# A change to a kernel

A Trainium2 kernel in raw Bass. Each change is traced through the code before it is run; then its result is given, and at the end why.

## The inputs

From the reference program:

~~~python
kernel_name = 'mk_lm_tower_d2_tok_ids1024_r4_42d55e'
~~~

The reference program's inputs, by name, type and shape:

~~~text
x: int32 [16, 128]
L0_tok_tok_emb: float32 [50257, 256]
L0_tok_pos_emb: float32 [5000, 256]
L0_tok_W_in: float32 [4, 1024, 256]
L0_tok_conv_w: float32 [4, 512, 1, 4]
L0_tok_conv_b: float32 [4, 512]
L0_tok_W_B: float32 [4, 64, 512]
L0_tok_W_C: float32 [4, 512, 64]
L0_tok_D_vec: float32 [4, 512]
L0_tok_W_out: float32 [4, 256, 512]
L0_tok_ln_g: float32 [4, 256]
L0_tok_ln_b: float32 [4, 256]
L0_attn_w_qkv: float32 [256, 3072]
L0_attn_w_out: float32 [1024, 256]
L0_attn_b_out: float32 [256]
L0_ffn_Wq: float32 [256, 256]
L0_ffn_bq: float32 [256]
L0_ffn_Wk: float32 [256, 256]
L0_ffn_bk: float32 [256]
L0_ffn_Wv: float32 [256, 256]
L0_ffn_bv: float32 [256]
L0_ffn_Wo: float32 [256, 256]
L0_ffn_bo: float32 [256]
L0_ffn_gW: float32 [256, 8]
L0_ffn_gb: float32 [8]
L0_ffn_W1: float32 [8, 256, 512]
L0_ffn_b1: float32 [8, 512]
L0_ffn_W2: float32 [8, 512, 256]
L0_ffn_b2: float32 [8, 256]
L0_ffn_ln1_g: float32 [256]
L0_ffn_ln1_b: float32 [256]
L0_ffn_ln2_g: float32 [256]
L0_ffn_ln2_b: float32 [256]
L1_attn_Wqkv: float32 [768, 256]
L1_attn_Wout: float32 [256, 256]
L1_ffn_router_w: float32 [16, 256]
L1_ffn_bias: float32 [16]
L1_ffn_gate_w: float32 [16, 256, 256]
L1_ffn_up_w: float32 [16, 256, 256]
L1_ffn_down_w: float32 [16, 256, 256]
L1_ffn_sh_gate_w: float32 [256, 512]
L1_ffn_sh_up_w: float32 [256, 512]
L1_ffn_sh_down_w: float32 [512, 256]
~~~

## The kernel

This version passes the check below. Parts that the changes do not touch are left out, as marked.

~~~python
from contextlib import ExitStack
import concourse.bass as bass
from concourse import mybir
F32 = mybir.dt.float32
I32 = mybir.dt.int32
F32R = mybir.dt.float32r
BF16 = mybir.dt.bfloat16
U32 = mybir.dt.uint32
ALU = mybir.AluOpType
ACT = mybir.ActivationFunctionType
AX_X = mybir.AxisListType.X
P = 128
SEQS = 16
TOK = 128
D = 256
KD = D // P
GROUPS = 4
TPG = SEQS // GROUPS
GT = TPG * TOK
LAYERS = 4
INNER = 512
KI = INNER // P
STATE = 64
TAPS = 4
DECAY, INP = 0.95, 0.05
EPS = 1e-5
HEADS = 16
BANK = 512
def after(eng, sem, count):
    if isinstance(count, int) and count <= 0:
        return
    eng.wait_ge(sem, count)
def at(i):
    return slice(i, i + 1) if isinstance(i, int) else bass.ds(i, 1)
class Kit:
    def __init__(self, nc, sems):
        self.nc, self.sems, self.mem = nc, sems, ExitStack()
    def sem(self, name):
        return self.sems.enter_context(self.nc.semaphore(name))
    def sb(self, name, shape, dt=F32):
        return self.mem.enter_context(self.nc.sbuf_tensor(name, shape, dt))
    def ps(self, name, shape):
        return self.mem.enter_context(self.nc.psum_tensor(name, shape, F32))
def token_stage(nc, sems, io, res, ident, eps, prefetch):
    k = Kit(nc, sems)
# ... lines 46 to 52 stand in the diff
        w_o = k.sb("w_o", [P, KI, D])
        conv_w = k.sb("conv_w", [P, LAYERS, KI, TAPS])
        conv_b = k.sb("conv_b", [P, LAYERS, KI])
        d_vec = k.sb("d_vec", [P, LAYERS, KI])
        ln_g = k.sb("tok_ln_g", [P, LAYERS, D])
        ln_b = k.sb("tok_ln_b", [P, LAYERS, D])
        gain = k.sb("gain", [P, 2, D])
# ... lines 60 to 66 stand in the diff
        stats = k.sb("tok_stats", [P, TPG, 6])
# ... lines 68 to 76 stand in the diff
            k.sem(n) for n in ("ids_in", "pos_in", "tok_consts_in", "w_in_in", "w_rest_in"))
        gathered = [k.sem("gathered%d" % g) for g in range(GROUPS)]
        xp_full, conv_done, gate_done, u_ready = (k.sem(n) for n in ("xp_full", "conv_done", "gate_done", "u_ready"))
        bu_full, bu_ready, scan_done = (k.sem(n) for n in ("bu_full", "bu_ready", "scan_done"))
# ... lines 81 to 87 stand in the diff
            if isinstance(lay, int) and not 0 <= lay < LAYERS:
                return None
            return lay * GROUPS + grp, lay, grp
        def run(eng, step):
            for g in range(GROUPS):
                step(0, g)
            with eng.Fori(1, LAYERS) as l:
                for g in range(GROUPS):
                    step(l, g)
            step(LAYERS, 0)
            step(LAYERS, 1)
        block = k.mem.enter_context(nc.Block())
        @block.sync
        def _(sp):
            sp.dma_start(ids[:], io["ids"]).then_inc(ids_in, 16)
            sp.dma_start(pos[:], io["pos"]).then_inc(pos_in, 16)
            sp.dma_start(w_in[:], io["w_in"][0]).then_inc(w_in_in, 16)
            sp.dma_start(conv_w[:], io["conv_w"]).then_inc(consts_in, 16)
            sp.dma_start(conv_b[:], io["conv_b"]).then_inc(consts_in, 16)
            sp.dma_start(w_b[:], io["w_b"][0]).then_inc(w_rest_in, 16)
            sp.dma_start(w_c[:], io["w_c"][0]).then_inc(w_rest_in, 16)
            sp.dma_start(w_o[:], io["w_o"][0]).then_inc(w_rest_in, 16)
            sp.dma_start(d_vec[:], io["d_vec"]).then_inc(consts_in, 16)
            sp.dma_start(decay[:], io["decay"]).then_inc(consts_in, 16)
            sp.dma_start(ln_g[:], io["tok_ln_g"].unsqueeze(0).to_broadcast([P, LAYERS, D])).then_inc(consts_in, 16)
            sp.dma_start(ln_b[:], io["tok_ln_b"].unsqueeze(0).to_broadcast([P, LAYERS, D])).then_inc(consts_in, 16)
            for g in range(GROUPS):
# ... lines 115 to 121 stand in the diff
                sp.dma_start(w_c[:], io["w_c"][at(l)].rearrange("l p n -> (l p) n")).then_inc(w_rest_in, 16)
                sp.dma_start(w_o[:], io["w_o"][at(l)].rearrange("l p k n -> (l p) k n")).then_inc(w_rest_in, 16)
        @block.gpsimd
        def _(pool):
            pool.wait_ge(ids_in, 16)
# ... lines 127 to 134 stand in the diff
                    pool.drain()
                    if grp == 0:
                        pool.tensor_copy(gain[:, 0:1, :], ln_g[:, at(lay), :])
                        pool.tensor_copy(gain[:, 1:2, :], ln_b[:, at(lay), :])
                        pool.drain()
                    after(pool, xn_ready, n + 1)
                    pool.tensor_tensor(rows, z[:], gain[:, 0:1, :].to_broadcast([P, TPG, D]), ALU.mult)
                    pool.drain()
                    pool.tensor_tensor(rows, rows, gain[:, 1:2, :].to_broadcast([P, TPG, D]),
                                       ALU.add).then_inc(res_ready, 1)
                if mid:
                    n, lay, grp = mid
# ... lines 147 to 153 stand in the diff
        def _(act):
# ... lines 155 to 163 stand in the diff
                    n = mid[0]
                    after(act, bu_full, n + 1)
                    after(act, scan_done, n)
                    act.activation(bu[:], b_ps[0:STATE, :], ACT.Copy, scale=INP).then_inc(bu_ready, 1)
                if fin and not new:
                    after(act, var_ready, fin[0] + 1)
                    act.activation(std[:], mv[:, :, 1], ACT.Sqrt, bias=eps[:, 0:1]).then_inc(std_ready, 1)
                if new:
                    n, lay, grp = new
# ... lines 173 to 179 stand in the diff
                            act.activation(bu[:], b_ps[0:STATE, :], ACT.Copy, scale=INP).then_inc(bu_ready, 1)
                        after(act, conv_done, n * KI + m + 1)
                        act.activation(u[:, grp % 2, m, :], u[:, grp % 2, m, :], ACT.Silu).then_inc(u_ready, 1)
# ... lines 183 to 195 stand in the diff
                                  ALU.add).then_inc(res_ready, 1)
            dve.wait_ge(consts_in, 16 * CONSTS)
# ... lines 198 to 208 stand in the diff
                    last = dve.scalar_tensor_tensor(acc[:, :, back:], xin[:, :, :TOK - back], w(TAPS - 1 - back),
                                                    acc[:, :, back:], ALU.mult, ALU.add)
                last.then_inc(conv_done, 1)
            def combine(mid, cs):
                n, lay, grp = mid
                for c in cs:
# ... lines 215 to 226 stand in the diff
                        dve.drain()
                        if b == 0:
                            after(dve, res_ready, GROUPS + n)
                        after(dve, d_full, n * 2 + b + 1)
                        dve.tensor_tensor(z[:, 2 * b:2 * b + 2, :], d_ps[:, b, :].rearrange("p (j d) -> p j d", j=2),
                                          res[:, grp * TPG + 2 * b:grp * TPG + 2 * b + 2, :],
                                          ALU.add).then_inc(z_done, 1)
                    dve.drain()
                    for j in range(TPG):
                        dve.bn_stats(stats[:, j, :], z[:, j, :])
                    dve.drain()
                    for j in range(TPG):
                        last = dve.bn_aggr(mv[:, j, :], stats[:, j, :])
                    last.then_inc(var_ready, 1)
                if mid:
                    n = mid[0]
                    dve.drain()
                    after(dve, bu_ready, n + 1)
                    dve.tensor_tensor_scan(state[:], decay[:], bu[:], 0.0, ALU.mult, ALU.add).then_inc(scan_done, 1)
                if new:
                    conv(new, 1)
                if fin:
                    dve.drain()
                    n, lay, grp = fin
                    after(dve, std_ready, n + 1)
                    dve.reciprocal(rstd[:], std[:])
                    dve.drain()
                    for j in range(TPG):
                        last = dve.tensor_scalar(z[:, j, :], z[:, j, :], mv[:, j, 0:1], rstd[:, j:j + 1],
                                                 ALU.subtract, ALU.mult)
                    last.then_inc(xn_ready, 1)
                if mid:
                    combine(mid, (0, 1))
                if new:
                    conv(new, 2)
                if mid:
# ... lines 263 to 291 stand in the diff
                for c in cs:
                    after(pe, comb_done, n * KI + c - 1)
                    pe.matmul(c_ps[:, c % 2, :], w_c[:, c * P:(c + 1) * P], state[:], start=True,
                              stop=True).then_inc(c_full, 1)
            def step(l, g):
                new, mid, fin = unit(l, g, 0), unit(l, g, 1), unit(l, g, 2)
                if new:
                    project_in(new, 0)
                    project_in(new, KI + 0)
                if mid:
# ... lines 302 to 308 stand in the diff
                    last.then_inc(bu_full, 1)
                if new:
                    project_in(new, 1)
                    project_in(new, KI + 1)
                if mid:
                    after(pe, scan_done, mid[0] + 1)
                    mix(mid, (0, 1))
                if new:
                    project_in(new, 2)
                    project_in(new, KI + 2)
                if mid:
                    mix(mid, (2, 3))
                if new:
# ... lines 322 to 329 stand in the diff
                        after(pe, z_done, (n - 1) * 2 + b + 1)
# ... lines 331 to 337 stand in the diff
def attention_stage(nc, sems, io, res, ident, eps, name, hd, w_qkv, w_out, weights_in, weights_count,
                    rope=None, qkv_bias=None, out_bias=None, mask_dram=None, onto=None, prefetch=None):
    k = Kit(nc, sems)
    inner = HEADS * hd
    pad = 64 if hd == 64 else 32
    half = hd // 2
    hpc = P // pad
    nch = HEADS // hpc
    no = inner // P
    qk_slices = 2 * inner // BANK
    vw = min(inner, BANK)
    v_slices = inner // vw
    nq = qk_slices + v_slices
    hps = 2 * HEADS // qk_slices
# ... lines 352 to 377 left out
    def ring_count(ring, s, phase, i):
        if isinstance(s, int):
# ... lines 380 to 383 left out
        return before + 1 + sum(1 for p, _ in ring[:n] if not isinstance(s, int) or 0 <= s - BACK[p] < SEQS)
    with k.mem:
        xs = k.sb(name + "xs", [P, D])
        xT = k.sb(name + "xT", [P, KD, TOK])
        qk = k.sb(name + "qk", [P, 2, 2 * HEADS, pad])
        vals = k.sb(name + "vals", [P, UNROLL, HEADS, hd + 1])
        qkT = k.sb(name + "qkT", [P, 2, nch, TOK])
        probs = k.sb(name + "probs", [P, 2, HEADS, TOK])
        pT = k.sb(name + "pT", [P, HEADS, TOK])
        heads = k.sb(name + "heads", [P, 2, HEADS, hd])
        oT = k.sb(name + "oT", [P, no, TOK])
# ... lines 395 to 405 left out
        if qkv_bias is not None:
            bias = k.sb(name + "bias", [P, 3 * inner])
        if out_bias is not None:
            bias_o = k.sb(name + "bias_o", [P, D])
            part = k.sb(name + "part", [P, D])
        if mask_dram is not None:
            mask = k.sb(name + "mask", [P, TOK])
            mask_b = k.sb(name + "mask_b", [P, hb, TOK], BF16)
            ident_b = k.sb(name + "ident_b", [P, P], BF16)
        q_ps = k.ps(name + "q_ps", [P, 2, BANK])
        tr_ps = k.ps(name + "tr_ps", [P, 2, BANK])
        s_ps = k.ps(name + "s_ps", [P, 2, BANK])
        av_ps = k.ps(name + "av_ps", [P, 2, BANK])
        S = lambda n: k.sem(name + n)
# ... lines 420 to 425 left out
        n_consts = 3 * bool(rope) + (qkv_bias is not None) + (out_bias is not None) + (mask_dram is not None)
        qk_done = qk_ready if rope else qk_taken
        v_on_dve = qkv_bias is not None
        def tile(s, back):
            t = s - back
            return None if isinstance(s, int) and not 0 <= t < SEQS else t
# ... lines 432 to 439 left out
        block = k.mem.enter_context(nc.Block())
        @block.sync
        def _(sp):
# ... lines 443 to 446 left out
            if qkv_bias is not None:
                sp.dma_start(bias[:], qkv_bias.to_broadcast([P, 3 * inner])).then_inc(consts_in, 16)
            if out_bias is not None:
                sp.dma_start(bias_o[:], out_bias.to_broadcast([P, D])).then_inc(consts_in, 16)
            if mask_dram is not None:
                sp.dma_start(mask[:], mask_dram).then_inc(consts_in, 16)
            if prefetch is not None:
# ... lines 454 to 460 left out
        def place(ring, s, j, phase, i):
            return (ring_count(ring, s if isinstance(s, int) else UNROLL + j, phase, i) - 1) % 2
# ... lines 463 to 465 left out
        def _(pool):
            pool.memset(vals[:, :, :, hd:hd + 1], 1.0)
            pool.memset(qk[:], 0.0).then_inc(set_up, 1)
            def step(s, j):
                t = tile(s, 0)
                if t is not None and rope:
                    for i in range(qk_slices):
# ... lines 473 to 475 left out
                        pool.tensor_tensor(out, out, turned[:, i % 2].rearrange("p h a d -> p h (a d)"),
                                           ALU.add).then_inc(qk_ready, 1)
            run(pool, step)
        @block.scalar
        def _(act):
            def copy_back(s, j, phase, i, out, width):
                at_ = ring_count(TR, s, phase, i)
                after(act, tr_full, at_)
                act.activation(out, tr_ps[:, place(TR, s, j, phase, i), 0:width],
                               ACT.Copy).then_inc(tr_taken, 1)
# ... lines 486 to 488 left out
            def step(s, j):
                for what, i in ACT_ORDER:
                    t = tile(s, BACK[{"v": "q", "exp": "s"}.get(what, what)])
                    if t is None:
                        continue
                    if what == "v" and not v_on_dve:
                        after(act, q_full, t * nq + qk_slices + i + 1)
                        act.activation(vals[:, j % UNROLL, i * vh:(i + 1) * vh, 0:hd],
                                       q_ps[:, (qk_slices + i) % 2, 0:vw].rearrange("p (h d) -> p h d", d=hd),
                                       ACT.Copy).then_inc(v_taken, 1)
# ... lines 499 to 502 left out
                    if what == "qk":
                        flat = qkT[:].rearrange("p a c t -> p (a c t)")
                        copy_back(s, j, "qk", i, flat[:, i * BANK:(i + 1) * BANK], BANK)
                    if what == "probs":
                        copy_back(s, j, "probs", i, pT[:, i * hb:(i + 1) * hb, :].rearrange("p h t -> p (h t)"), BANK)
                    if what == "out":
                        w = min(4, no) * TOK
                        copy_back(s, j, "out", i, oT[:, 4 * i:4 * i + min(4, no), :].rearrange("p c t -> p (c t)"), w)
                    if what == "norm":
                        copy_back(s, j, "norm", 0, xT[:].rearrange("p c t -> p (c t)"), KD * TOK)
            run(act, step)
        @block.vector
        def _(dve):
            dve.wait_ge(consts_in, 16 * n_consts)
            dve.wait_ge(set_up, 1)
            def rotate(t, j, i):
                x = q_ps[:, i % 2, :].rearrange("p (h a d) -> p h a d", h=hps, a=2)
                out = qk_view(t, j, i * hps, hps).rearrange("p h (a d) -> p h a d", a=2)
                wide = lambda c: c[:].unsqueeze(1).to_broadcast([P, hps, half])
                both = cos[:].unsqueeze(1).unsqueeze(1).to_broadcast([P, hps, 2, half])
# ... lines 523 to 527 left out
            if mask_dram is not None:
                dve.tensor_copy(mask_b[:], mask[:].unsqueeze(1).to_broadcast([P, hb, TOK]))
# ... lines 530 to 538 left out
            def slice_qk(t, s, j, i):
# ... lines 540 to 542 left out
                else:
                    dve.tensor_tensor(qk_view(t, j, i * hps, hps),
                                      q_ps[:, i % 2, :].rearrange("p (h d) -> p h d", d=hd),
                                      bias[:, i * BANK:(i + 1) * BANK].rearrange("p (h d) -> p h d", d=hd),
                                      ALU.add).then_inc(qk_taken, 1)
            def slice_v(t, s, j, i):
                if v_on_dve:
                    after(dve, q_full, t * nq + qk_slices + i + 1)
                    dve.tensor_tensor(
# ... lines 552 to 554 left out
                        ALU.add).then_inc(v_taken, 1)
            def softmax_in(t, s, j, b):
# ... lines 557 to 561 left out
                dve.tensor_tensor(rows, sc, top[:].unsqueeze(2).to_broadcast([P, hb, TOK]),
                                  ALU.subtract).then_inc(s_taken, 1)
            def heads_out(t, s, j, b):
# ... lines 565 to 568 left out
                to, share = heads[:, (j - 2) % 2], rsum[:].unsqueeze(2).to_broadcast([P, hav, hd])
# ... lines 570 to 575 left out
            def project_out(t, s, j, i):
                row = res[:, at(t), :].rearrange("p o d -> p (o d)")
                if onto is not None:
                    src = onto[:, at(t), :].rearrange("p o d -> p (o d)")
                    dve.tensor_scalar(src, row, mv[:, at(t), 0], rstd[:, at(t)], ALU.subtract, ALU.mult)
# ... lines 581 to 583 left out
                if out_bias is not None:
                    dve.tensor_tensor(part[:], o, bias_o[:], ALU.add).then_inc(av_taken, 1)
                    dve.drain()
                    dve.tensor_tensor(row, row, part[:], ALU.add)
                else:
                    dve.tensor_tensor(row, row, o, ALU.add).then_inc(av_taken, 1)
            def norm_next(t, s, j, i):
                row = res[:, at(t), :].rearrange("p o d -> p (o d)")
                if not isinstance(s, int) or s >= 0:
                    after(dve, tr_full, ring_count(TR, s - 1, "norm", 0))
                dve.tensor_scalar(xs[:], row, mv[:, at(t), 0], rstd[:, at(t)],
                                  ALU.subtract, ALU.mult).then_inc(xs_ready, 1)
            WORK = {"q": (slice_qk, "q"), "v": (slice_v, "q"), "s": (softmax_in, "s"), "av": (heads_out, "av"),
                    "proj": (project_out, "proj"), "xs": (norm_next, "norm")}
            def step(s, j):
                for what, i in DVE_ORDER:
                    work, kind = WORK[what]
                    t = tile(s, BACK[kind])
                    if t is not None:
# ... lines 603 to 606 left out
        def _(pe):
            pe.wait_ge(set_up, 1)
            pe.wait_ge(weights_in, weights_count)
            if mask_dram is not None:
                pe.wait_ge(mask_set, 1)
            def turn(s, j, phase, i, blocks):
                at_ = ring_count(TR, s, phase, i)
                after(pe, tr_taken, at_ - 2)
                for n, blk in enumerate(blocks):
                    last = pe.transpose(tr_ps[:, place(TR, s, j, phase, i), n * TOK:(n + 1) * TOK],
                                        blk, ident[:])
                last.then_inc(tr_full, 1)
            def project(t, s, j, i):
# ... lines 620 to 626 left out
                width = BANK if i < qk_slices else vw
                for kc in range(KD):
# ... lines 629 to 682 left out
def load_expert(sp, io, name, store, e, par, biased):
    w_up, w_dn, b_up, w_in = store
    up, dn = io[name + "up"][at(e)], io[name + "dn"][at(e)]
    chunks = dn.shape[2]
    sp.dma_start(w_up[:, par], up.rearrange("e p k n -> (e p) k n")).then_inc(w_in[par], 16)
    sp.dma_start(w_dn[:, par, 0:chunks], dn.rearrange("e p k n -> (e p) k n")).then_inc(w_in[par], 16)
    if biased:
        b = io[name + "b_up"][at(e)]
        sp.dma_start(b_up[:, par], b.rearrange("e p c -> (e p) c")).then_inc(w_in[par], 16)
def experts_stage(nc, sems, io, res, ident, eps, name, n_exp, n_routed, chunks, gated, acc, store, out=None):
    k = Kit(nc, sems)
    E, R = n_exp, n_routed
    w_up, w_dn, b_up, w_in = store
    NUP = 4
    UNITS = E * GROUPS
    with k.mem:
        x_hi = k.sb(name + "x_hi", [P, KD, SEQS * TOK], F32R)
        x_lo = k.sb(name + "x_lo", [P, KD, SEQS * TOK], F32R)
# ... lines 701 to 704 left out
        zero = k.sb(name + "zero", [P, 1])
# ... lines 706 to 740 left out
        S = lambda n: k.sem(name + n)
        consts_in = S("consts_in")
        var_ready, std_ready, xn_ready, x_ready = S("var_ready"), S("std_ready"), S("xn_ready"), S("x_ready")
        t_full, xT_ready, r_full = S("t_full"), S("xT_ready"), S("r_full")
# ... lines 745 to 747 left out
        w_split, r_split, x_lo_ready = [S("w_split_even"), S("w_split_odd")], S("r_split"), S("x_lo_ready")
# ... lines 749 to 774 left out
        def _(sp):
            sp.dma_start(router[:], io[name + "router"]).then_inc(consts_in, 16)
            sp.dma_start(r_bias[:], io[name + "r_bias"].to_broadcast([P, R])).then_inc(consts_in, 16)
            sp.dma_start(lt[:], io["lt%d" % lt.shape[1]]).then_inc(consts_in, 16)
            if not gated:
                sp.dma_start(b_dn[:], io[name + "b_dn"]).then_inc(consts_in, 16)
                for n, key in enumerate(("ln1_g", "ln1_b", "ln2_g", "ln2_b")):
                    sp.dma_start(ln[:, n, :], io[name + key].to_broadcast([P, D])).then_inc(consts_in, 16)
            with sp.Fori(1, E // 2) as i:
                for par in range(2):
                    sp.wait_ge(w_split[par], i)
                    load_expert(sp, io, name, store, i * 2 + par, par, not gated)
            if out is not None:
                for g in range(GROUPS):
                    sp.wait_ge(acc_done, 2 * (UNITS - GROUPS + g + 1))
                    sp.dma_start(out.rearrange("(t p) d -> p t d", p=P)[:, g * TPG:(g + 1) * TPG, :],
                                 acc[:, g * TPG:(g + 1) * TPG, :]).then_inc(stored, 16)
                sp.wait_ge(stored, 16 * GROUPS)
# ... lines 793 to 795 left out
        def _(pool):
            def split(e, par):
                pair = 0 if isinstance(e, int) else e - par
                pool.drain()
                pool.wait_ge(w_in[par], pair * (PER_EXPERT // 2) + PER_EXPERT)
# ... lines 801 to 808 left out
                pool.tensor_tensor(dn_lo[:, par], w_dn[:, par, 0:chunks], dn_hi[:, par].bitcast(F32),
                                   ALU.subtract).then_inc(w_split[par], 1)
            pool.memset(zero[:], 0.0)
            split(0, 0)
            if not gated:
                pool.wait_ge(consts_in, 16 * n_consts)
                for g in range(GROUPS):
# ... lines 816 to 820 left out
                    pool.tensor_tensor(rows, rows, scaled(1), ALU.add).then_inc(x_ready, 1)
# ... lines 822 to 825 left out
            if not gated:
                for g in range(GROUPS):
# ... lines 828 to 832 left out
                    pool.tensor_tensor(xn[:], xn[:], scaled(3), ALU.add)
                    pool.drain()
                    pool.tensor_tensor(rows, rows, xn[:], ALU.add).then_inc(x_ready, 1)
        @block.scalar
        def _(act):
            act.wait_ge(consts_in, 16 * n_consts)
            for g in range(GROUPS):
                act.wait_ge(var_ready, g + 1)
                act.activation(std[:], mv[:, :, 1], ACT.Sqrt, bias=eps[:, 0:1]).then_inc(std_ready, 1)
                for kc in range(KD):
                    act.wait_ge(t_full, g * KD + kc + 1)
                    act.activation(x_hi[:, kc, g * GT:(g + 1) * GT], up_ps[:, kc, :], ACT.Copy).then_inc(xT_ready, 1)
            if gated:
# ... lines 846 to 851 left out
            def step(n, e, par, g):
                if e is None:
                    return
                for f in range(chunks):
                    if gated:
                        after(act, up_full, n * 4 + 2 * f + 1)
                        after(act, prod_ready, (n - 1) * chunks + f + 1)
                        act.activation(silu[:, f, :], up_ps[:, 2 * f, :], ACT.Silu).then_inc(silu_ready, 1)
# ... lines 860 to 865 left out
                if gated:
                    for f in range(chunks):
                        after(act, prod_ready, n * chunks + f + 1)
                        act.activation(h_hi[:, g % 2, f, :], h[:, f, :], ACT.Copy).then_inc(h_hi_ready, 1)
            run(act, step)
            if not gated:
                for g in range(GROUPS):
                    act.wait_ge(wT_full, g + 1)
                    act.activation(wT[:, g * GT:(g + 1) * GT], up_ps[0:E, g, :], ACT.Copy).then_inc(wT_ready, 1)
                for g in range(GROUPS):
# ... lines 876 to 878 left out
        def _(dve):
            dve.wait_ge(consts_in, 16 * n_consts)
            def norm(g, var, stdr, xnr, xn_free, count):
# ... lines 882 to 893 left out
                for j in range(TPG):
                    last = dve.tensor_scalar(xn[:, j, :], rows[:, j, :], mv[:, j, 0:1], rstd[:, j:j + 1],
                                             ALU.subtract, ALU.mult)
                last.then_inc(xnr, 1)
            def ranks(values, out_rank, tri, groups, n):
# ... lines 899 to 901 left out
                other = values.unsqueeze(2).to_broadcast(shape)
                own = values.unsqueeze(3).to_broadcast(shape)
# ... lines 904 to 907 left out
                dve.tensor_tensor(e4, e4, tri[:].unsqueeze(1).to_broadcast(shape), ALU.mult)
                dve.drain()
                dve.tensor_tensor(g4, g4, e4, ALU.add)
                dve.drain()
                dve.tensor_reduce(out_rank, g4, AX_X, ALU.add)
                dve.drain()
            def wide(t, n):
                return t.unsqueeze(2).to_broadcast([P, SEQS, n])
            dve.tensor_copy(r_hi[:], router[:])
            dve.drain()
            dve.tensor_tensor(r_lo[:], router[:], r_hi[:].bitcast(F32), ALU.subtract).then_inc(r_split, 1)
            def low_part(g):
                for kc in range(KD):
                    there = slice(g * GT, (g + 1) * GT)
                    dve.wait_ge(xT_ready, g * KD + kc + 1)
                    dve.tensor_tensor(x_lo[:, kc, there], up_ps[:, kc, :], x_hi[:, kc, there].bitcast(F32),
                                      ALU.subtract).then_inc(x_lo_ready, 1)
            for g in range(GROUPS):
                norm(g, var_ready, std_ready, xn_ready, t_full if gated else x_ready, g * KD if gated else g)
                if g:
                    low_part(g - 1)
            low_part(GROUPS - 1)
            dve.drain()
            if gated:
# ... lines 932 to 936 left out
                dve.tensor_tensor(choice[:], score[:], r_bias[:].unsqueeze(1).to_broadcast([P, SEQS, R]), ALU.add)
# ... lines 938 to 942 left out
                dve.tensor_reduce(group[:].rearrange("p t g -> p (t g)"), q_rank, AX_X, ALU.add)
# ... lines 944 to 946 left out
                dve.tensor_scalar(g_rank[:], group[:], -1.0, None, ALU.add)
                keep = lambda t: t[:].rearrange("p t g -> p (t g)").unsqueeze(2).to_broadcast([P, SEQS * 4, 4])
                dve.tensor_tensor(quads, quads, keep(group), ALU.mult)
                dve.drain()
                dve.tensor_tensor(quads, quads, keep(g_rank), ALU.add)
# ... lines 952 to 955 left out
                fourth = best[:, :, 3].unsqueeze(2).to_broadcast([P, SEQS, R])
# ... lines 957 to 959 left out
                dve.tensor_reduce(total[:], above[:], AX_X, ALU.add)
                flat = lambda x: x[:].rearrange("p t r -> p (t r)")
                dve.tensor_tensor_scan(flat(rank), flat(going), flat(level), 0.0, ALU.mult, ALU.add)
                dve.drain()
                dve.tensor_tensor(rank[:], rank[:], wide(total[:], R), ALU.add)
# ... lines 965 to 967 left out
                dve.tensor_tensor(above[:], above[:], level[:], ALU.add)
# ... lines 969 to 971 left out
                dve.tensor_reduce(total[:], choice[:], AX_X, ALU.add)
                dve.drain()
                dve.tensor_scalar(total[:], total[:], 1e-20, None, ALU.add)
# ... lines 975 to 979 left out
            else:
                dve.wait_ge(r_full, 1)
                dve.tensor_tensor(score[:], up_ps[:, 2, 0:SEQS * R].rearrange("p (t r) -> p t r", r=R),
                                  r_bias[:].unsqueeze(1).to_broadcast([P, SEQS, R]), ALU.add)
# ... lines 984 to 986 left out
                dve.tensor_tensor(score[:], score[:], wide(total[:], R), ALU.subtract).then_inc(score_in, 1)
                dve.wait_ge(score_out, 1)
                dve.tensor_reduce(total[:], score[:], AX_X, ALU.add)
# ... lines 990 to 996 left out
            def step(n, e, par, g):
                if gated and e is not None:
# ... lines 999 to 1004 left out
                if e is not None:
                    for f in range(chunks):
                        after(dve, h_hi_ready, n * chunks + f + 1)
                        dve.tensor_tensor(h_lo[:, g % 2, f, :], h[:, f, :], h_hi[:, g % 2, f, :].bitcast(F32),
                                          ALU.subtract).then_inc(h_ready, 1)
                prev = before(n, e, par, g)
                if prev:
                    m, pe_, ppar, pg = prev
                    dve.drain()
                    for b in range(2):
                        after(dve, dn_full, m * 2 + b + 1)
                        for j in range(2):
                            t = pg * TPG + 2 * b + j
                            last = dve.scalar_tensor_tensor(
                                acc[:, t, :], dn_ps[:, 2 * (pg % 2) + b, j * D:(j + 1) * D], weight[:, t, at(pe_)],
                                acc[:, t, :], ALU.mult, ALU.add)
                        last.then_inc(acc_done, 1)
            run(dve, step)
            if not gated:
                for b in range(SEQS // 2):
# ... lines 1025 to 1027 left out
                    dve.tensor_tensor(rows, rows, dn_ps[:, b % 4, :].rearrange("p (j d) -> p j d", j=2),
                                      ALU.add).then_inc(bias_done, 1)
                for g in range(GROUPS):
                    norm(g, var2_ready, std2_ready, xn2_ready, x_ready, GROUPS + g)
        @block.tensor
        def _(pe):
# ... lines 1034 to 1040 left out
            for g in range(GROUPS):
                pe.wait_ge(xn_ready if gated else x_ready, g + 1)
                for kc in range(KD):
                    after(pe, x_lo_ready, (g - 1) * KD + kc + 1)
                    for j in range(TPG):
                        src = xn[:, j, kc * P:(kc + 1) * P] if gated else acc[:, g * TPG + j, kc * P:(kc + 1) * P]
                        last = pe.transpose(up_ps[:, kc, j * TOK:(j + 1) * TOK], src, ident[:])
                    last.then_inc(t_full, 1)
            pe.wait_ge(x_lo_ready, GROUPS * KD)
            pe.wait_ge(r_split, 1)
            for t in range(SEQS):
                last = product(up_ps[:, 2, t * R:(t + 1) * R], KD, lambda kc, x: (x_hi, x_lo)[x][
                    :, kc, t * TOK:(t + 1) * TOK], lambda kc, r: (r_hi, r_lo)[r][:, kc, :])
            last.then_inc(r_full, 1)
            pe.wait_ge(score_out if gated else score_in, 1)
            def step(n, e, par, g):
                if e is not None:
                    pe.wait_ge(w_split[par], 1 if isinstance(n, int) else i_of(e, par) + 1)
                    for c in range(NUP):
                        if gated:
# ... lines 1061 to 1063 left out
                        product(up_ps[:, c, :], KD, lambda kc, w: (up_hi, up_lo)[w][:, par, kc, c * P:(c + 1) * P],
                                lambda kc, x: (x_hi, x_lo)[x][:, kc, g * GT:(g + 1) * GT]).then_inc(up_full, 1)
                prev = before(n, e, par, g)
                if prev:
                    m, pe_, ppar, pg = prev
                    after(pe, h_ready, m * chunks + chunks)
                    for b in range(2):
                        after(pe, acc_done, (m - 2) * 2 + b + 1)
                        for j in range(2):
                            t = 2 * b + j
                            last = product(dn_ps[:, 2 * (pg % 2) + b, j * D:(j + 1) * D], chunks,
                                           lambda f, x: (h_hi, h_lo)[x][:, pg % 2, f, t * TOK:(t + 1) * TOK],
# ... lines 1076 to 1078 left out
            if not gated:
                pe.wait_ge(weights_ready, 1)
                for g in range(GROUPS):
                    for j in range(TPG):
                        t = g * TPG + j
                        last = pe.transpose(up_ps[0:E, g, j * TOK:(j + 1) * TOK], weight[:, t, :], ident[:])
                    last.then_inc(wT_full, 1)
                pe.wait_ge(wT_ready, GROUPS)
                pe.wait_ge(acc_done, 2 * UNITS)
                for b in range(SEQS // 2):
                    after(pe, bias_done, b - 3)
                    for j in range(2):
                        t = 2 * b + j
                        last = pe.matmul(dn_ps[:, b % 4, j * D:(j + 1) * D], wT[:, t * TOK:(t + 1) * TOK],
                                         b_dn[:], start=True, stop=True)
                    last.then_inc(bias_full, 1)
def build(nc, io, out):
    with ExitStack() as sems:
        res = sems.enter_context(nc.sbuf_tensor("res", [P, SEQS, D], F32))
        ident = sems.enter_context(nc.sbuf_tensor("ident", [P, P], F32))
        eps = sems.enter_context(nc.sbuf_tensor("eps", [P, 1], F32))
        ident_in = sems.enter_context(nc.semaphore("ident_in"))
        eps_set = sems.enter_context(nc.semaphore("eps_set"))
        with nc.Block() as block:
            @block.sync
            def _(sp):
                sp.dma_start(ident[:], io["ident"]).then_inc(ident_in, 16)
                sp.wait_ge(ident_in, 16)
            @block.vector
# ... lines 1108 to 1118 stand in the diff
            keep = first if name == "a0_" else sems
            w[name] = (keep.enter_context(nc.sbuf_tensor(name + "w_qkv", [P, KD, 3 * HEADS * hd], F32)),
                       keep.enter_context(nc.sbuf_tensor(name + "w_out", [P, HEADS * hd // P, D], F32)),
                       sems.enter_context(nc.semaphore(name + "weights_in")), 32)
        def load_attention(sp):
            for name in heads_dim:
                sp.dma_start(w[name][0][:], io[name + "w_qkv"]).then_inc(w[name][2], 16)
                sp.dma_start(w[name][1][:], io[name + "w_out"]).then_inc(w[name][2], 16)
        def first_experts(name, biased):
            def load(sp):
                for e in range(2):
                    load_expert(sp, io, name, store[name], e, e, biased)
            return load
        token_stage(nc, sems, io, res, ident, eps, load_attention)
# ... lines 1133 to 1138 stand in the diff
                            prefetch=first_experts("m0_", True))
            experts_stage(nc, sems, io, res, ident, eps, "m0_", 8, 8, 4, False, mixed, store["m0_"])
        attention_stage(nc, sems, io, res, ident, eps, "a1_", 16, *w["a1_"],
                        rope=(io["cos16"], io["sin16"], io["nsin16"]), mask_dram=io["mask"],
                        prefetch=first_experts("m1_", False))
        experts_stage(nc, sems, io, res, ident, eps, "m1_", 18, 16, 2, True, res, store["m1_"], out=out)
def kernel(**inputs):
    import numpy as np
    import concourse.bacc as bacc
    from concourse.bass_utils import run_bass_kernel_spmd
    a = {n: np.asarray(v) for n, v in inputs.items()}
    def rows(w):
        *lead, kk, n = w.shape
        return np.moveaxis(w.reshape(*lead, kk // P, P, n), -3, -2)
    def cols(v):
# ... lines 1154 to 1161 left out
    t = {"ids": a["x"].T, "emb": a["L0_tok_tok_emb"], "pos": a["L0_tok_pos_emb"][:TOK]}
    t["w_in"] = rows(a["L0_tok_W_in"].transpose(0, 2, 1))
    t["w_b"] = rows(a["L0_tok_W_B"].transpose(0, 2, 1))
    t["w_c"] = a["L0_tok_W_C"].transpose(0, 2, 1)
    t["w_o"] = rows(a["L0_tok_W_out"].transpose(0, 2, 1))
    t["conv_w"] = np.moveaxis(a["L0_tok_conv_w"][:, :, 0, :].reshape(LAYERS, KI, P, TAPS), 2, 0)
    t["conv_b"] = cols(a["L0_tok_conv_b"])
    t["d_vec"] = cols(a["L0_tok_D_vec"])
    t["tok_ln_g"], t["tok_ln_b"] = a["L0_tok_ln_g"], a["L0_tok_ln_b"]
    decay = np.full((STATE, GT), DECAY, np.float32)
    decay[:, ::TOK] = 0.0
    t["decay"] = decay
    t["ident"] = np.eye(P, dtype=np.float32)
    t["cos64"], t["sin64"] = rope(TOK, 32)
    t["cos16"], t["sin16"] = rope(TOK, 8)
    t["nsin64"], t["nsin16"] = -t["sin64"], -t["sin16"]
    i = np.arange(TOK)
# ... lines 1179 to 1195 left out
    for n in ("ln1_g", "ln1_b", "ln2_g", "ln2_b"):
        t["m0_" + n] = a["L0_ffn_" + n][None]
# ... lines 1198 to 1205 left out
    gate = experts(a["L1_ffn_gate_w"], a["L1_ffn_sh_gate_w"]).reshape(18, D, 2, P)
    up = experts(a["L1_ffn_up_w"], a["L1_ffn_sh_up_w"]).reshape(18, D, 2, P)
    t["m1_up"] = rows(np.stack([gate, up], 3).reshape(18, D, 4 * P))
# ... lines 1209 to 1214 left out
    out = nc.dram_tensor("out_0", (SEQS * TOK, D), F32, kind="ExternalOutput").ap()
    build(nc, io, out)
    r = run_bass_kernel_spmd(nc, [arrays], core_ids=[0])
    return r.results[0]["out_0"].reshape(SEQS, TOK, D)
~~~

## The check

Each version is built for the chip and then run in the instruction-level simulator with its race detector on. The run must end, and the outputs must be finite and agree with the reference within bounds. A version can fail by a data race, a semaphore race, a deadlock, NaN or inf, wrong values, a read of memory that it has not written, or a refusal by the build. The simulator fills memory that was never written with NaN and refuses most reads of bytes that still belong to an earlier tile. The race detector takes semaphore waits and drains, with what follows from them, as order. Queue order serves between TensorE's matmuls and transposes, except in the row-tile case below; on another engine it does not order a compute instruction's write after an earlier compute instruction's read, whatever the distance. It also counts as data races, when nothing orders them, two engines on one PSUM bank and 32-partition quadrant, reads included; two matmuls from different row tiles of one tiling mode into one bank and quadrant; and two Pool instructions in which different Q7 cores both read or both write the same 16 partitions, the cores being counted from each operand's start partition. A wait on an engine's compute instruction covers its earlier compute instructions. Most reads of SBUF or PSUM bytes last written under another tensor's name are refused, padding included.

## Change 1, to the kernel above

~~~diff
--- before.py
+++ after.py
@@ -46,7 +46,11 @@
     with k.mem:
         ids = k.sb("ids", [P, SEQS], I32)
         pos = k.sb("pos", [P, D])
-        xT = k.sb("tok_xT", [P, KD, SEQS * TOK])
+        x_hi = k.sb("tok_x_hi", [P, KD, SEQS * TOK], F32R)
+        x_lo = k.sb("tok_x_lo", [P, KD, SEQS * TOK], F32R)
+        w_hi = k.sb("w_in_hi", [P, KD, 2 * INNER], F32R)
+        w_lo = k.sb("w_in_lo", [P, KD, 2 * INNER], F32R)
+        zero = k.sb("tok_zero", [P, 1])
         w_in = k.sb("w_in", [P, KD, 2 * INNER])
         w_b = k.sb("w_b", [P, KI, STATE])
         w_c = k.sb("w_c", [STATE, INNER])
@@ -60,7 +64,6 @@
         decay = k.sb("decay", [STATE, GT])
         u = k.sb("u", [P, 2, KI, GT])
         gate = k.sb("gate", [P, 2, KI, GT])
-        y = k.sb("y", [P, 2, KI, GT])
         bu = k.sb("bu", [STATE, GT])
         state = k.sb("state", [STATE, GT])
         z = k.sb("tok_z", [P, TPG, D])
@@ -68,9 +71,9 @@
         mv = k.sb("tok_mv", [P, TPG, 2])
         std = k.sb("tok_std", [P, TPG])
         rstd = k.sb("tok_rstd", [P, TPG])
-        xp_ps = k.ps("xp_ps", [P, 2, BANK])
-        b_ps = k.ps("b_ps", [P, BANK])
+        xp_ps = k.ps("xp_ps", [P, 3, BANK])
         c_ps = k.ps("c_ps", [P, 2, BANK])
+        b_ps = c_ps[:, 0, :]
         d_ps = k.ps("d_ps", [P, 2, BANK])
         t_ps = k.ps("t_ps", [P, BANK])
         ids_in, pos_in, consts_in, w_in_in, w_rest_in = (
@@ -81,7 +84,8 @@
         c_full, comb_done, y_ready = (k.sem(n) for n in ("c_full", "comb_done", "y_ready"))
         d_full, z_done, var_ready, std_ready, xn_ready = (
             k.sem(n) for n in ("d_full", "z_done", "tok_var_ready", "tok_std_ready", "tok_xn_ready"))
-        res_ready, t_full, xT_ready = (k.sem(n) for n in ("res_ready", "tok_t_full", "tok_xT_ready"))
+        res_ready, t_full = (k.sem(n) for n in ("res_ready", "tok_t_full"))
+        x_hi_ready, x_lo_ready, w_split = (k.sem(n) for n in ("tok_x_hi_ready", "tok_x_lo_ready", "w_in_split"))
         CONSTS = 6
         def unit(l, g, back):
             lay, grp = l + (g - back) // GROUPS, (g - back) % GROUPS
@@ -115,7 +119,7 @@
                 sp.wait_ge(gathered[g], 16 * TPG)
             prefetch(sp)
             with sp.Fori(1, LAYERS) as l:
-                sp.wait_ge(xp_full, l * GROUPS * 2 * KI)
+                sp.wait_ge(w_split, l * 2 * KI)
                 sp.dma_start(w_in[:], io["w_in"][at(l)].rearrange("l p k n -> (l p) k n")).then_inc(w_in_in, 16)
                 sp.wait_ge(d_full, l * GROUPS * 2)
                 sp.dma_start(w_b[:], io["w_b"][at(l)].rearrange("l p k n -> (l p) k n")).then_inc(w_rest_in, 16)
@@ -127,8 +131,23 @@
             for t in range(SEQS):
                 pool.indirect_dma_start(res[:, t, :], None, io["emb"], bass.IndirectOffsetOnAxis(
                     ap=ids[:, t:t + 1].bitcast(U32), axis=0)).then_inc(gathered[t // TPG], 16)
+            def split_w_in(l):
+                for m in range(KI):
+                    for c in (m, KI + m):
+                        cols = slice(c * P, (c + 1) * P)
+                        pool.drain()
+                        after(pool, xp_full, (l * GROUPS - 1) * 2 * KI + 2 * m + 1 + c // KI)
+                        after(pool, w_in_in, (l + 1) * 16)
+                        pool.tensor_tensor(w_hi[:, :, cols], w_in[:, :, cols],
+                                           zero[:].unsqueeze(1).to_broadcast([P, KD, P]), ALU.add)
+                        pool.drain()
+                        pool.tensor_tensor(w_lo[:, :, cols], w_in[:, :, cols], w_hi[:, :, cols].bitcast(F32),
+                                           ALU.subtract).then_inc(w_split, 1)
+            pool.memset(zero[:], 0.0)
             def step(l, g):
                 fin, mid = unit(l, g, 2), unit(l, g, 1)
+                if g == 0 and not isinstance(l, int):
+                    split_w_in(l)
                 if fin:
                     n, lay, grp = fin
                     rows = res[:, grp * TPG:(grp + 1) * TPG, :]
@@ -147,7 +166,7 @@
                     after(pool, gate_done, n * KI + KI)
                     for c in range(KI):
                         after(pool, comb_done, n * KI + c + 1)
-                        pool.tensor_tensor(y[:, grp % 2, c, :], y[:, grp % 2, c, :], gate[:, grp % 2, c, :],
+                        pool.tensor_tensor(u[:, grp % 2, c, :], u[:, grp % 2, c, :], gate[:, grp % 2, c, :],
                                            ALU.mult).then_inc(y_ready, 1)
             run(pool, step)
         @block.scalar
@@ -155,9 +174,9 @@
             def turn_back(n, grp):
                 for kc in range(KD):
                     after(act, t_full, n * KD + kc + 1)
-                    act.activation(xT[:, kc, grp * GT:(grp + 1) * GT], t_ps[:], ACT.Copy).then_inc(xT_ready, 1)
-            for g in range(GROUPS):
-                turn_back(g, g)
+                    act.activation(x_hi[:, kc, grp * GT:(grp + 1) * GT], t_ps[:], ACT.Copy).then_inc(x_hi_ready, 1)
+            for n in range(2):
+                turn_back(n, n)
             def step(l, g):
                 new, mid, fin = unit(l, g, 0), unit(l, g, 1), unit(l, g, 2)
                 if mid and not new:
@@ -173,7 +192,7 @@
                     after(act, y_ready, (n - 2) * KI + KI)
                     for m in range(KI):
                         after(act, xp_full, n * 2 * KI + 2 * m + 2)
-                        act.activation(gate[:, grp % 2, m, :], xp_ps[:, 1, :], ACT.Silu).then_inc(gate_done, 1)
+                        act.activation(gate[:, grp % 2, m, :], xp_ps[:, 2, :], ACT.Silu).then_inc(gate_done, 1)
                         if m == 0 and mid:
                             after(act, bu_full, mid[0] + 1)
                             after(act, scan_done, mid[0])
@@ -183,13 +202,27 @@
                         if m == 0 and fin:
                             after(act, var_ready, fin[0] + 1)
                             act.activation(std[:], mv[:, :, 1], ACT.Sqrt, bias=eps[:, 0:1]).then_inc(std_ready, 1)
-                if fin:
-                    turn_back(fin[0] + GROUPS, fin[2])
+                if new:
+                    turn_back(new[0] + 2, (g + 2) % GROUPS)
             run(act, step)
         @block.vector
         def _(dve):
+            dve.wait_ge(w_in_in, 16)
+            dve.tensor_copy(w_hi[:], w_in[:])
+            dve.drain()
+            dve.tensor_tensor(w_lo[:], w_in[:], w_hi[:].bitcast(F32), ALU.subtract).then_inc(w_split, 2 * KI)
             dve.wait_ge(pos_in, 16)
+            def low_part(n, grp, kc):
+                there = slice(grp * GT, (grp + 1) * GT)
+                dve.drain()
+                after(dve, x_hi_ready, n * KD + kc + 1)
+                dve.tensor_tensor(x_lo[:, kc, there], t_ps[:], x_hi[:, kc, there].bitcast(F32),
+                                  ALU.subtract).then_inc(x_lo_ready, 1)
             for g in range(GROUPS):
+                if g == 2:
+                    for n in range(2):
+                        for kc in range(KD):
+                            low_part(n, n, kc)
                 dve.wait_ge(gathered[g], 16 * TPG)
                 rows = res[:, g * TPG:(g + 1) * TPG, :]
                 dve.tensor_tensor(rows, rows, pos[:].unsqueeze(1).to_broadcast([P, TPG, D]),
@@ -198,11 +231,13 @@
             def conv(new, m):
                 dve.drain()
                 n, lay, grp = new
+                if m == 0:
+                    after(dve, d_full, (n - 2) * 2 + 2)
                 after(dve, xp_full, n * 2 * KI + 2 * m + 1)
                 acc = u[:, grp % 2, m, :].rearrange("p (s t) -> p s t", s=TPG)
-                xin = xp_ps[:, 0, :].rearrange("p (s t) -> p s t", s=TPG)
+                xin = xp_ps[:, m % 2, :].rearrange("p (s t) -> p s t", s=TPG)
                 w = lambda tap: conv_w[:, at(lay), m, tap]
-                dve.tensor_scalar(u[:, grp % 2, m, :], xp_ps[:, 0, :], w(TAPS - 1), conv_b[:, at(lay), m],
+                dve.tensor_scalar(u[:, grp % 2, m, :], xp_ps[:, m % 2, :], w(TAPS - 1), conv_b[:, at(lay), m],
                                   ALU.mult, ALU.add)
                 for back in range(1, TAPS):
                     dve.drain()
@@ -215,12 +250,14 @@
                     dve.drain()
                     after(dve, u_ready, n * KI + KI)
                     after(dve, c_full, n * KI + c + 1)
-                    dve.scalar_tensor_tensor(y[:, grp % 2, c, :], u[:, grp % 2, c, :], d_vec[:, at(lay), c],
+                    dve.scalar_tensor_tensor(u[:, grp % 2, c, :], u[:, grp % 2, c, :], d_vec[:, at(lay), c],
                                              c_ps[:, c % 2, :], ALU.mult, ALU.add).then_inc(comb_done, 1)
             def step(l, g):
                 new, mid, fin = unit(l, g, 0), unit(l, g, 1), unit(l, g, 2)
                 if new:
                     conv(new, 0)
+                    if mid:
+                        low_part(new[0] + 1, (g + 1) % GROUPS, 1)
                 if fin:
                     n, lay, grp = fin
                     for b in range(2):
@@ -263,29 +300,35 @@
                     combine(mid, (2, 3))
                 if new:
                     conv(new, 3)
+                    low_part(new[0] + 2, (g + 2) % GROUPS, 0)
             run(dve, step)
         @block.tensor
         def _(pe):
             def turn(n, grp, kc):
                 after(pe, res_ready, n + 1)
-                after(pe, xT_ready, n * KD + kc)
+                after(pe, x_lo_ready, n * KD + kc)
                 for j in range(TPG):
                     last = pe.transpose(t_ps[:, j * TOK:(j + 1) * TOK],
                                         res[:, grp * TPG + j, kc * P:(kc + 1) * P], ident[:])
                 last.then_inc(t_full, 1)
-            for g in range(GROUPS):
+            for n in range(2):
                 for kc in range(KD):
-                    turn(g, g, kc)
+                    turn(n, n, kc)
             def project_in(new, m):
                 n, lay, grp = new
                 if m == 0:
-                    after(pe, w_in_in, (lay + 1) * 16)
-                    after(pe, xT_ready, (n + 1) * KD)
+                    after(pe, x_lo_ready, (n + 1) * KD)
                 gated = m >= KI
-                after(pe, gate_done if gated else conv_done, n * KI + m % KI)
+                after(pe, w_split, lay * 2 * KI + 2 * (m % KI) + 1 + int(gated))
+                if gated:
+                    after(pe, gate_done, n * KI + m % KI)
+                else:
+                    after(pe, conv_done, n * KI + m - 1)
+                bank = xp_ps[:, 2 if gated else m % 2, :]
                 for kc in range(KD):
-                    last = pe.matmul(xp_ps[:, int(gated), :], w_in[:, kc, m * P:(m + 1) * P],
-                                     xT[:, kc, grp * GT:(grp + 1) * GT], start=(kc == 0), stop=(kc == KD - 1))
+                    for w, x in ((w_hi, x_hi), (w_hi, x_lo), (w_lo, x_hi)):
+                        last = pe.matmul(bank, w[:, kc, m * P:(m + 1) * P], x[:, kc, grp * GT:(grp + 1) * GT],
+                                         start=(kc == 0 and w is w_hi and x is x_hi), stop=(kc == KD - 1 and w is w_lo))
                 last.then_inc(xp_full, 1)
             def mix(mid, cs):
                 n, lay, grp = mid
@@ -302,7 +345,7 @@
                     n, lay, grp = mid
                     after(pe, w_rest_in, (lay + 1) * 48)
                     after(pe, u_ready, n * KI + KI)
-                    after(pe, bu_ready, n)
+                    after(pe, comb_done, (n - 1) * KI + 3)
                     for c in range(KI):
                         last = pe.matmul(b_ps[0:STATE, :], w_b[:, c, :], u[:, grp % 2, c, :],
                                          start=(c == 0), stop=(c == KI - 1))
@@ -322,8 +365,8 @@
                     project_in(new, 3)
                     project_in(new, KI + 3)
                 for b in range(2):
-                    if fin:
-                        turn(fin[0] + GROUPS, fin[2], b)
+                    if new:
+                        turn(new[0] + 2, (g + 2) % GROUPS, b)
                     if mid:
                         n, lay, grp = mid
                         after(pe, y_ready, n * KI + KI)
@@ -331,7 +374,7 @@
                         for j in (2 * b, 2 * b + 1):
                             for c in range(KI):
                                 last = pe.matmul(d_ps[:, b, (j % 2) * D:(j % 2 + 1) * D],
-                                                 y[:, grp % 2, c, j * TOK:(j + 1) * TOK], w_o[:, c, :],
+                                                 u[:, grp % 2, c, j * TOK:(j + 1) * TOK], w_o[:, c, :],
                                                  start=(c == 0), stop=(c == KI - 1))
                         last.then_inc(d_full, 1)
             run(pe, step)
@@ -1108,11 +1151,6 @@
             def _(dve):
                 dve.memset(eps[:], EPS).then_inc(eps_set, 1)
                 dve.wait_ge(eps_set, 1)
-        w_up = sems.enter_context(nc.sbuf_tensor("w_up", [P, 2, KD, 4 * P], F32))
-        w_dn = sems.enter_context(nc.sbuf_tensor("w_dn", [P, 2, 4, D], F32))
-        b_up = sems.enter_context(nc.sbuf_tensor("b_up", [P, 2, 4], F32))
-        store = {n: (w_up, w_dn, b_up, [sems.enter_context(nc.semaphore(n + "w_in_even")),
-                                        sems.enter_context(nc.semaphore(n + "w_in_odd"))]) for n in ("m0_", "m1_")}
         heads_dim = {"f0_": 16, "a1_": 16, "a0_": 64}
         w, first = {}, ExitStack()
         for name, hd in heads_dim.items():
@@ -1133,6 +1171,11 @@
         attention_stage(nc, sems, io, res, ident, eps, "a0_", 64, *w["a0_"],
                         rope=(io["cos64"], io["sin64"], io["nsin64"]), out_bias=io["a0_b_out"])
         first.close()
+        w_up = sems.enter_context(nc.sbuf_tensor("w_up", [P, 2, KD, 4 * P], F32))
+        w_dn = sems.enter_context(nc.sbuf_tensor("w_dn", [P, 2, 4, D], F32))
+        b_up = sems.enter_context(nc.sbuf_tensor("b_up", [P, 2, 4], F32))
+        store = {n: (w_up, w_dn, b_up, [sems.enter_context(nc.semaphore(n + "w_in_even")),
+                                        sems.enter_context(nc.semaphore(n + "w_in_odd"))]) for n in ("m0_", "m1_")}
         with nc.sbuf_tensor("mixed", [P, SEQS, D], F32) as mixed:
             attention_stage(nc, sems, io, res, ident, eps, "f0_", 16, *w["f0_"],
                             qkv_bias=io["f0_b_qkv"], out_bias=io["f0_b_out"], onto=mixed,
~~~

### Trace

**1. Hunks in order.**
- Buffers: xT becomes x_hi and x_lo (F32R). w_hi, w_lo and zero are added, and y goes.
- PSUM: xp_ps grows to 3 banks, and b_ps becomes c_ps bank 0.
- Semaphores: xT_ready goes. x_hi_ready, x_lo_ready and w_split arrive.
- SP: the w_in reload waits on w_split.
- Pool: split_w_in runs at g==0 of layers 1 to 3, and the y product is done in place in u.
- ACT: turn_back writes x_hi. Two prologue turns, then unit new+2 each step. Gate reads xp bank 2.
- DVE: splits layer 0's w_in. Adds low_part, a d_full wait in conv, xp bank m%2, and an in-place combine.
- PE: turns run two units ahead. project_in has three products per kc. The bu wait changes, and d reads u.
- build: the expert store is allocated after `first.close()`.

**2. Space and names.** Token stage: x adds 16384 B per partition, w_hi and w_lo add 16384, zero adds 4. y frees 2·4·512·4 = 16384, and the store moved out frees 8192+8192+32. Net is −28 B before padding. PSUM is 3+2+2+1 = 8 banks, as before (2+1+2+2+1). `store` is used only by first_experts' closure and experts_stage, both called after its new place. The a0 call has no prefetch. a0's weights are the last allocated, so closing `first` frees the top. Space and names close.

**3. Layer 0 split.** DVE waits `w_in_in, 16`, copies w_in to w_hi, drains, subtracts into w_lo, and increments w_split by 8. Is an increment of 8 legal? The Trainium skill's overview lists compute increments as by 1; its PSUM and TensorE pages set no such limit. The Bass text says they "can" increment by 1 and shows no refusal. This remains a small doubt. PE's layer 0 waits run 1 to 8, all met at once.

**4. w_in reload.** SP at l=1 waits 8, after both DVE reads of w_in. At l=2 it waits 16, after all eight Pool subtractions of layer 1. Each subtraction follows its add with a drain. Pool waits `(l + 1) * 16`, which is 32 at l=1, and only one DMA is in flight on this semaphore. Closed.

**5. Overwriting w_hi and w_lo.** At l=1, m=0, Pool waits xp_full 24+1 = 25 for chunk 0 and 26 for chunk KI+0. At m=3 these are 31 and 32. PE emits 0, KI+0, 1, KI+1 and so on, so unit 3's chunk m is count 24+2m+1 and its gate one more. Each column block is rewritten after its last read. PE's layer 1 waits are 8+2m+1+gated, the order in which Pool increments. Pool increments follow DVE's 8 through xp_full, so no wait has two possible sources. zero is written by memset before the first step and drained. Its view [P,1,1] broadcasts to [P,KD,P].

**6. t_ps rotation.** Prologue: turns (0,0),(0,1),(1,0),(1,1) need res_ready 1 and 2, which DVE gives at g=0,1 before the low parts placed at g==2.
- x_lo_ready then reaches 4.
- Unit 0 step: turn(2,0) waits 4, ACT gives x_hi_ready 5, low_part(2,0) gives 5, turn(2,1) waits 5.
- Unit 1 step: low_part(2,1) waits x_hi_ready 6 and gives 6. turn(3,0) waits 6.

Order is PE, ACT, DVE, PE, so no two engines share the bank.

**7. Can turns two ahead see old residuals?** Turn of unit n waits res_ready n+1. With four initial increments, that is fin unit n−4, the fin of the same step (new−2). At new=4, turn(6) needs 7, so fin 2 is done. Last: new=15, turn(17) needs 18, so fin 13, which Pool performs in step(3,3). Units 16 and 17 are turned uselessly, but low_part(16,1) and (17,0) supply the waits (35 for turn(17,1)). Nothing waits for low_part(17,1).

**8. Does a cycle arise at a layer edge?** Pool at step(1,0) splits before fin 2. The split needs unit 3's projections, which PE issues in step(0,3) before its turns. Those need conv and gate of unit 3, gated by d_full 4 and y_ready 8, units of earlier steps. PE step(0,3) needs y_ready of mid 2, which Pool gave before the split. PE's unit 4 projections then follow the split. Fin 2 follows xn_ready from DVE step(1,0), whose conv 0 needs only that projection. In one step DVE reaches low_part(new+2,0) last; it needs turn 0, then Pool fin, then xn_ready earlier on DVE. ACT supplies std_ready before its turn_back. No cycle.

**9. xp banks.** u chunk m uses bank m%2, last read by chunk m−2. `n * KI + m - 1` counts chunk m−2 done. For n=1, m=0 it is 3: chunk 2 of unit 0. Gate has bank 2 alone and waits `n * KI + m % KI`. x_lo_ready (n+1)·2 covers both halves of x: low_part(n,1) is in DVE step n−1. Only the first matmul has start, and only the last w_lo one has stop. The lost lo·lo term is tiny.

**10. b_ps in c_ps bank 0.** The bu matmul for n waits comb_done 4(n−1)+3, so combine c=2, the bank's last reader, is done; c=3 uses bank 1. For n=0 the count is −1 and is skipped. ACT's earlier read of bu precedes scan, scan_done, mix, c_full and that comb_done, so dropping the bu_ready wait loses nothing. Mix c=0 overwrites bu only after `scan_done, mid[0] + 1`, which follows bu_ready.

**11. u as y.** Combine c writes u after c_full n·4+c+1. PE increments it after all four bu matmuls read u, and the TensorE page says matmuls complete in program order. The Silu is covered by u_ready. Pool multiplies after comb_done, and d reads after y_ready n·4+4. Conv of unit n+2 waits d_full 2n+2 at m=0, and later chunks follow on DVE. For units 0 and 1 the count is not positive and no earlier reader exists.

**12. x_hi and x_lo reuse.** ACT rewrites a group after t_full of unit n, which follows PE's reads of unit n−4 and DVE's low parts through x_lo_ready 2n. DVE writes x_lo after that ACT write. x_hi and x_lo are both written before project_in's wait passes. low_part's operands, one PSUM and one SBUF, suit VectorE.

**13. Weighing.** No race, starvation or stale read was found. The riskiest new access is combine and product in place in u, closed by `after(dve, d_full, (n - 2) * 2 + 2)` and the c_full wait. Remaining doubts are the increment of 8 and unseen builder rules. The forecast is a pass.

Verdict before the run: it passes the check (chance of passing: 83 in 100).

### Result

The version passed the check.

## Why change 1 passed

A near version deadlocked:

~~~text
DeadlockException: Deadlock detected!
simulate(): machine quiescent with 7 timeline(s) still parked — deadlock:
  The program has branches, so an instruction said to be still to come may never run.
  Core 0: PL is stuck at I-412 (TensorTensor, kernel.py:141): w_in_in (Sem108) is 64 and must be >= 80. Everything found on this core that adds to it has run; SP I-110 (DMACopy, kernel.py:123) is the last in program order.
  Core 0: DVE is stuck at I-1851 (EventSemaphore, just before kernel.py:268): res_ready (Sem129) is 18 and must be >= 19. PL I-284 (TensorTensor, kernel.py:160) adds 1 on each pass of its loop, and PL is stuck in that loop at I-412; 5 more instructions would add to it.
[cut]
~~~

From that version to this one:

~~~diff
--- before.py
+++ after.py
@@ -132,11 +132,11 @@
                 pool.indirect_dma_start(res[:, t, :], None, io["emb"], bass.IndirectOffsetOnAxis(
                     ap=ids[:, t:t + 1].bitcast(U32), axis=0)).then_inc(gathered[t // TPG], 16)
-            def split_w_in(s):
+            def split_w_in(l):
                 for m in range(KI):
                     for c in (m, KI + m):
                         cols = slice(c * P, (c + 1) * P)
                         pool.drain()
-                        after(pool, xp_full, s * 2 * KI + 2 * m + 1 + c // KI)
-                        after(pool, w_in_in, (s + 1) * 4 + 16)
+                        after(pool, xp_full, (l * GROUPS - 1) * 2 * KI + 2 * m + 1 + c // KI)
+                        after(pool, w_in_in, (l + 1) * 16)
                         pool.tensor_tensor(w_hi[:, :, cols], w_in[:, :, cols],
                                            zero[:].unsqueeze(1).to_broadcast([P, KD, P]), ALU.add)
@@ -147,4 +147,6 @@
             def step(l, g):
                 fin, mid = unit(l, g, 2), unit(l, g, 1)
+                if g == 0 and not isinstance(l, int):
+                    split_w_in(l)
                 if fin:
                     n, lay, grp = fin
@@ -167,6 +169,4 @@
                         pool.tensor_tensor(u[:, grp % 2, c, :], u[:, grp % 2, c, :], gate[:, grp % 2, c, :],
                                            ALU.mult).then_inc(y_ready, 1)
-                if g == GROUPS - 1:
-                    split_w_in(l * GROUPS + g)
             run(pool, step)
         @block.scalar
~~~

The easiest place to break is the Pool wait on `w_in_in`. SP loads `w_in` once before its loop and once per pass of `with sp.Fori(1, LAYERS)`: four loads, so the count ends at 64.

This version calls `split_w_in(l)` under `if g == 0 and not isinstance(l, int)`. `run` passes the integers 0 and `LAYERS` outside the loop, so only l = 1, 2, 3 split. They wait `(l + 1) * 16` = 32, 48 and 64, all of which arrive.

The near version split at `g == GROUPS - 1` with s = l·4+3. Its `(s + 1) * 4 + 16` gives 32, 48, 64 and, at s = 15, 80. That last split prepares a layer that does not exist. The message shows it: Pool at `w_in_in` 64 needing 80, with every found increment already run.

DVE's stall follows. At fin 15, `after(dve, res_ready, GROUPS + n)` needs 19. The four initial increments plus fins 0 to 13 give 18, and fin 14 sits behind the stuck Pool.

The deciding rule is in the code and the message: a wait may not exceed what its increments can total. The `xp_full` counts agree too, 25 to 32 at l = 1 and 89 to 96 at l = 3, the latter being units 0 to 11 complete.

The trace in hindsight. The forecast was right. Steps 4 and 5 decided it, through the `w_in_in` and `xp_full` counts. Step 4 computed only l=1 and l=2 and did not test the integer guard for the tail steps; l=3 needs 64 and the tail makes no split. The near version broke at the last trip of the loop, at the end of Pool's step(3,3), not in the tail steps.

Step 8 is false in "whose conv 0 needs only that projection": `after(dve, d_full, (n - 2) * 2 + 2)` also asks 6 at n=4, and `low_part(5, 1)` stands before that fin. Both are fed by PE's step(0,3), so its no-cycle conclusion holds.

The increment of 8 in step 3 is accepted by the build and simulator; the overview lists compute increments as by 1, and a chip run is not run.

To carry over. When a per-layer split is moved within a pipelined loop, compute its wait at the last trip and in the integer tail steps, and compare it with the number of loads the issuing queue makes.
